# A change to a kernel

A Trainium2 kernel in raw Bass. Each change is traced through the code before it is run; then its result is given, and at the end why.

## The inputs

From the reference program:

~~~python
kernel_name = 'mk_xattn_ffn_d2_seqx_r8_1a2919'
~~~

The reference program's inputs, by name, type and shape:

~~~text
x: float32 [8, 128, 128]
ctx_1024: float32 [8, 120, 128]
mask_BxS2_bk0: bool [8, 120]
L0_xattn_Wv: float32 [8, 8]
L0_xattn_Wk: float32 [8, 8]
L0_xattn_Wq: float32 [8, 8]
L0_xattn_Wo: float32 [128, 128]
L0_xattn_bo: float32 [128]
L0_ffn_shared_up: float32 [2, 64, 128]
L0_ffn_shared_down: float32 [2, 128, 64]
L0_ffn_routed_up: float32 [16, 64, 128]
L0_ffn_routed_down: float32 [16, 128, 64]
L0_ffn_router_w: float32 [16, 128]
L1_xattn_Wq: float32 [128, 128]
L1_xattn_bq: float32 [128]
L1_xattn_Wk: float32 [128, 128]
L1_xattn_bk: float32 [128]
L1_xattn_Wv: float32 [128, 128]
L1_xattn_bv: float32 [128]
L1_xattn_Wo: float32 [128, 128]
L1_xattn_bo: float32 [128]
L1_ffn_q_node_w: float32 [15, 128]
L1_ffn_q_node_b: float32 [15]
L1_ffn_q_w1: float32 [16, 128, 64]
L1_ffn_q_b1: float32 [16, 64]
L1_ffn_q_w2: float32 [16, 64, 128]
L1_ffn_q_b2: float32 [16, 128]
L1_ffn_k_node_w: float32 [15, 128]
L1_ffn_k_node_b: float32 [15]
L1_ffn_k_w1: float32 [16, 128, 64]
L1_ffn_k_b1: float32 [16, 64]
L1_ffn_k_w2: float32 [16, 64, 128]
L1_ffn_k_b2: float32 [16, 128]
L1_ffn_v_node_w: float32 [15, 128]
L1_ffn_v_node_b: float32 [15]
L1_ffn_v_w1: float32 [16, 128, 64]
L1_ffn_v_b1: float32 [16, 64]
L1_ffn_v_w2: float32 [16, 64, 128]
L1_ffn_v_b2: float32 [16, 128]
~~~

## The kernel

This version passes the check below. Parts that the changes do not touch are left out, as marked.

~~~python
from contextlib import ExitStack
import concourse.bass as bass
from concourse import mybir
F32 = mybir.dt.float32
F32R = mybir.dt.float32r
F16 = mybir.dt.float16
BF16 = mybir.dt.bfloat16
U8 = mybir.dt.uint8
ALU = mybir.AluOpType
ACT = mybir.ActivationFunctionType
AX = mybir.AxisListType
B, T, D = 8, 128, 128
S2 = 120
HEADS, HD = 16, 8
BLOCKS, TILES = 4, 4
HALF = B // 2
NT = HALF * T
NK = HALF * S2
UNITS = B * TILES
VCOLS = 3 * HD + 1
EXPERTS, TOPK, PAIRS = 16, 4, 9
NETS, LEAVES, NODES, CHUNKS = 3, 16, 15, 8
UPB = NETS * CHUNKS
SEL = 64
EPS = 1e-5
SCALE = float(D) ** -0.5
NEG = -1e9
RING = 4
LAG0, LAG = 3, 2
CUTS, CUT = 6, 512
CUTS0, CUT0 = 3, 384
BIG = 2.0 ** 100
NORMS = ((0, 0), (0, 1), (1, 0), (1, 1), (2, 0), (3, 0), (2, 1), (3, 1))
C_ID, C_SX, C_BX, C_SK, C_BK, C_PART, C_LEAF, C_END = 0, 128, 129, 130, 131, 132, 135, 151
V_BK, V_BV, V_BQ, V_END = 0, 1, 2, 3
R_BO0, R_BO1, R_NB, R_END = 0, 128, 256, 256 + NETS * NODES
def build(nc: bass.Bass, x, ctx, ctxT, mask, consts, gsel, blockw, woT, up0, down0, router,
          attnw, cols, rows, w1, w2, nodew, leafb, out):
    stack = ExitStack()
    with stack:
        def sb(name, shape, dt=F32):
            return stack.enter_context(nc.sbuf_tensor(name, shape, dt))
        def sem(name):
            return stack.enter_context(nc.semaphore(name))
        bank = [stack.enter_context(nc.psum_tensor(f"bank{i}", [128, 512], F32)) for i in range(8)]
        TA, OUT = bank[0], bank[1]
        SC, SCT = (bank[2], bank[4]), (bank[3], bank[5])
        SIDE0, OTURN = bank[6], bank[7]
        UP, GATE, ACC = (bank[4], bank[5]), (bank[6], bank[3]), bank[7]
        FUP, FACC = bank[4:7], (bank[7], bank[3])
        TURN, SIDE, MIX = bank[0], bank[1], bank[2]
        c_sb = sb("c_sb", [128, C_END])
        ident = c_sb[:, C_ID:C_ID + 128]
        idb = sb("idb", [128, 128], BF16)
        gsel_sb = sb("gsel_sb", [48, PAIRS - 1, 128], BF16)
        x0 = sb("x0", [T, B, D])
        ctx_sb = sb("ctx_sb", [S2, B, D])
        ctxT_sb = sb("ctxT_sb", [D, B * S2])
        blockw_sb = sb("blockw_sb", [128, 3, 128])
        woT_sb = sb("woT_sb", [128, 128])
# ... lines 61 to 83 left out
        xh, xl = sb("xh", [D, 2, NT], F32R), sb("xl", [D, 2, NT], F32R)
        brep = sb("brep", [128, BLOCKS, 128])
        cvo = sb("cvo", [128, 128])
        xrep = sb("xrep", [T, BLOCKS * TILES, 4, HD])
        ring = sb("ring", [128, 2 * RING, NT], F32R)
        acth, actl = ring[:, 0:RING, :], ring[:, RING:2 * RING, :]
        usplit = ring[:, 0:2, :]
        kst = ring[:, 2:4, 0:BLOCKS * S2].rearrange("p i (j k) -> p i j k", j=BLOCKS)
        xst = ring[:, 4:6, :].rearrange("p i (j t) -> p i j t", j=BLOCKS)
        vparts = sb("vparts", [S2, B, HEADS, VCOLS], BF16)
        negmax = sb("negmax", [T, 4, BLOCKS], BF16)
        probs_buf = sb("probs_buf", [128, 3, BLOCKS * T])
        probT = probs_buf[0:S2, :, :]
        probh, probl = sb("probh", [S2, 3, BLOCKS * T], F16), sb("probl", [S2, 3, BLOCKS * T], F16)
        rden = sb("rden", [T, HEADS])
        osum = sb("osum", [T, D])
        onorm = sb("onorm", [T, D])
# ... lines 101 to 147 left out
        s_late, s_stored = sem("late_loaded"), sem("stored")
        s_idb, s_gsel, s_memset, s_selzero = sem("idb_ready"), sem("gsel_ready"), sem("memset_done"), sem("selrow_zeroed")
        s_fold, s_brep, s_cvo = sem("folded"), sem("brep_ready"), sem("cvo_ready")
        s_kraw, s_ksign, s_kst = sem("k_stack_raw"), sem("k_signed"), sem("k_stack")
        s_stats, s_mv, s_ve, s_rstd, s_xn = sem("stats"), sem("meanvar"), sem("vareps"), sem("rstd"), sem("xn")
        s_xrep, s_xraw, s_xsign, s_xst = sem("xrep"), sem("x_stack_raw"), sem("x_signed"), sem("x_stack")
        s_vp, s_xbo = sem("value_parts"), sem("xbo")
        s_sc, s_nm, s_sT, s_p, s_ph, s_pl, s_pv = (
            sem("scores"), sem("negmax"), sem("scoresT"), sem("probT"), sem("prob_hi"), sem("prob_lo"), sem("pv"))
        s_rd, s_on, s_onp, s_onT, s_y0, s_x1 = (
# ... lines 158 to 160 left out
        s_tp, s_xnT, s_xh, s_xl = sem("xn_transposed"), sem("xnT"), sem("xh"), sem("xl")
        s_lg, s_lsh, s_lex, s_gstep, s_gp, s_gTp, s_gT = (
            sem("logits"), sem("logits_shifted"), sem("logits_exp"), sem("gate_step"), sem("gate_parts"),
            sem("gateT_psum"), sem("gateT"))
        s_up, s_gb, s_ge, s_ga, s_ah, s_al, s_dn = (
            sem("moe_up"), sem("gate_spread"), sem("gelu"), sem("gated"), sem("act_hi"), sem("act_lo"), sem("moe_down"))
        s_yT, s_yb, s_x2 = sem("moe_yT"), sem("moe_y"), sem("x2")
        s_ck, s_ckr, s_vo, s_mk = sem("ctx_product"), sem("ctx_product_read"), sem("vo_ready"), sem("mask_step")
        s_as, s_am, s_ae, s_apT, s_aT, s_av, s_x3 = (
            sem("attn1_scores"), sem("attn1_step"), sem("attn1_exp"), sem("attn1_pT_psum"), sem("attn1_pT"),
            sem("attn1_out"), sem("x3"))
        s_lb, s_ns, s_tree, s_selrow, s_selp, s_selT = (
            sem("leaf_bias_step"), sem("node_scores"), sem("tree_step"), sem("selrow"), sem("selT_psum"), sem("selT"))
        s_fu, s_fh, s_fl, s_fd, s_net, s_qkv = (
            sem("ffn_up"), sem("ffn_hi"), sem("ffn_lo"), sem("ffn_down"), sem("net_out"), sem("net_taken"))
        s_vb, s_vn, s_ds, s_dm, s_de, s_dpT, s_dT, s_do, s_dr, s_out = (
            sem("v_back"), sem("v_rows"), sem("self_scores"), sem("self_step"), sem("self_exp"), sem("self_pT_psum"),
            sem("self_pT"), sem("self_out"), sem("self_rec"), sem("out_ready"))
        def out_bank(b):
            return TA if b == B - 1 else OTURN
        block = stack.enter_context(nc.Block())
        @block.sync
        def _(sp):
            sp.dma_start(blockw_sb[:, :, :], blockw).then_inc(s_early, 16)
            sp.dma_start(c_sb[:, :], consts).then_inc(s_early, 16)
            sp.dma_start(ctxT_sb[:, :], ctxT).then_inc(s_early, 16)
            sp.dma_start(woT_sb[:, :], woT).then_inc(s_early, 16)
            sp.dma_start(ctx_sb[:, :, :], ctx.rearrange("b s d -> s b d")).then_inc(s_ctx, 16)
            sp.dma_start(staged[:, UP0], up0).then_inc(s_w0, 16)
            sp.dma_start(staged[:, DOWN0], down0).then_inc(s_w0, 16)
            sp.wait_ge(s_lo0, 2 * CUTS0)
            sp.dma_start(staged[:, :], w1).then_inc(s_w1, 16)
            sp.wait_ge(s_lo1, CUTS)
            sp.dma_start(staged[:, :], w2).then_inc(s_w2, 16)
            for b in range(B):
                sp.wait_ge(s_out, b + 1)
                sp.dma_start(out[b, :, :], xres[:, b, :]).then_inc(s_stored, 16)
            sp.wait_ge(s_stored, 16 * B)
        @block.gpsimd
        def _(pool):
            def reciprocal_deviation(k):
                pool.wait_ge(s_mv, k + 1)
                pool.tensor_scalar(vareps[:, k, :], meanvar[:, k, :, 1], EPS, None, ALU.add).then_inc(s_ve, 1)
                pool.wait_ge(s_ve, k + 1)
                pool.tensor_tensor(rstd[:, k, :], vareps[:, k, :], minushalf[:, :], ALU.pow).then_inc(s_rstd, 1)
            def prob_lo(n):
                pool.wait_ge(s_ph, n + 1)
                if n >= 3:
                    pool.wait_ge(s_pv, n - 2)
                pool.tensor_tensor(probl[:, n % 3, :], probT[:, n % 3, :], probh[:, n % 3, :], ALU.subtract).then_inc(s_pl, 1)
            def xlo(k):
                pool.wait_ge(s_xh, k + 1)
                pool.tensor_tensor(xl[:, k % 2, :], xnT[:, :], xh[:, k % 2, :].bitcast(F32), ALU.subtract).then_inc(s_xl, 1)
            def moe_lo(m):
                pool.wait_ge(s_ah, m + 1)
                if m >= RING:
                    pool.wait_ge(s_dn, m - RING + 1)
                src = gated[:, m % RING, :] if m % PAIRS else gelu[:, m % 2, :]
                pool.tensor_tensor(actl[:, m % RING, :], src, acth[:, m % RING, :].bitcast(F32), ALU.subtract
                                   ).then_inc(s_al, 1)
            def w2_lo(k):
                pool.wait_ge(s_hi2, k + 1)
                c = slice(k * CUT, (k + 1) * CUT)
                pool.tensor_tensor(w2l[:, c], staged[:, c], w2h[:, c].bitcast(F32), ALU.subtract).then_inc(s_lo2, 1)
            pool.memset(minushalf[:, :], -0.5).then_inc(s_memset, 1)
            pool.memset(vparts[:, :, :, 3 * HD:VCOLS], 1.0).then_inc(s_memset, 1)
            pool.memset(selrow[:, :, 3, :, :], 0.0).then_inc(s_selzero, 1)
            pool.wait_ge(s_memset, 1)
            reciprocal_deviation(0)
            pool.wait_ge(s_early, 16 * 4)
            pool.tensor_copy(idb[:, :], ident).then_inc(s_idb, 1)
            reciprocal_deviation(1)
            for n in range(UNITS):
# ... lines 234 to 273 left out
        def _(act):
            act.dma_start(x0[:, :, :], x.rearrange("b t d -> t b d")).then_inc(s_x, 16)
            act.dma_start(rows_sb[:, :], rows.broadcast_to([128, R_END])).then_inc(s_mid, 16)
            act.dma_start(router_sb[:, :], router).then_inc(s_mid, 16)
            act.dma_start(attnw_sb[:, :, :], attnw).then_inc(s_mid, 16)
            act.dma_start(cols_sb[:, :], cols).then_inc(s_mid, 16)
            act.dma_start(mask_u8[:, :], mask.broadcast_to([128, B * S2])).then_inc(s_mid, 16)
            act.dma_start(gsel_f32, gsel).then_inc(s_mid, 16)
            act.dma_start(nodew_sb[:, :], nodew).then_inc(s_late, 16)
            act.dma_start(leafb_sb[:, :, :], leafb).then_inc(s_late, 16)
            def sign_x(b):
                act.wait_ge(s_xraw, b + 1)
                if b:
                    act.wait_ge(s_xst, b)
                act.activation(usplit[:, 0, :], TA[:, :], ACT.Identity, scale=c_sb[:, C_SX:C_SX + 1]).then_inc(s_xsign, 1)
            def sign_k(b):
                act.wait_ge(s_kraw, b + 1)
                if b:
                    act.wait_ge(s_kst, b)
                act.activation(usplit[:, 1, 0:BLOCKS * S2], TA[:, 0:BLOCKS * S2], ACT.Identity, scale=c_sb[:, C_SK:C_SK + 1]
                               ).then_inc(s_ksign, 1)
            def value_part(k):
                act.wait_ge(s_ctx, 16)
                if k:
                    act.wait_ge(s_vp, 2)
                src = ctx_sb if k == 0 else shared[0:S2, 4 * NT:6 * NT].rearrange("s (b d) -> s b d", b=B)
                act.activation(vparts[:, :, :, k * HD:(k + 1) * HD].rearrange("s b h e -> s (b h) e"),
                               src[:, :, :].rearrange("s b (h e) -> s (b h) e", e=HD), ACT.Copy).then_inc(s_vp, 1)
            def exp_unit(n):
                act.wait_ge(s_sT, n + 1)
                if n >= 3:
                    act.wait_ge(s_pl, n - 2)
                act.activation(probT[:, n % 3, :], SCT[n % 2][0:S2, :], ACT.Exp, scale=SCALE).then_inc(s_p, 1)
            def prob_hi(n):
                act.wait_ge(s_p, n + 1)
                if n >= 3:
                    act.wait_ge(s_pv, n - 2)
                act.activation(probh[:, n % 3, :], probT[:, n % 3, :], ACT.Copy).then_inc(s_ph, 1)
            def turn_out(b):
                act.wait_ge(s_onp, b + 1)
                if b:
                    act.wait_ge(s_y0, b)
                act.activation(onT[:, :], out_bank(b)[:, 0:T], ACT.Copy).then_inc(s_onT, 1)
            def context_product(i):
                act.wait_ge(s_ck, i + 1)
                if i == 0:
                    act.wait_ge(s_gsel, 1)
                    act.wait_ge(s_vp, 4)
                dst, bias = [(kT1, V_BK), (vT1, V_BV), (aK, None), (cB, None)][i // 2]
                h = i % 2
                kw = {} if bias is None else {"bias": cols_sb[:, bias:bias + 1]}
                act.activation(dst[:, h * NK:(h + 1) * NK], SIDE0[:, 0:NK], ACT.Identity, **kw).then_inc(s_ckr, 1)
            def split_x(k):
                q = (0, 1, 3, 5)[k]
                act.wait_ge(s_xnT, q + 1)
                if k >= 2:
                    act.wait_ge(s_up, PAIRS * (k - 1))
                act.activation(xh[:, k % 2, :], xnT[:, :], ACT.Copy).then_inc(s_xh, 1)
            def exp_logits(h):
                act.wait_ge(s_lsh, h + 1)
                act.activation(lexp[:, :, :], lshift[:, :, :], ACT.Exp).then_inc(s_lex, 1)
            def w0_hi(k):
                if k == 0:
                    act.wait_ge(s_w0, 32)
                hi, c = (up0h, down0h)[k // CUTS0], slice(k % CUTS0 * CUT0, (k % CUTS0 + 1) * CUT0)
                act.activation(hi[:, c], staged[:, k * CUT0:(k + 1) * CUT0], ACT.Copy).then_inc(s_hi0, 1)
            def w1_hi(k):
                if k == 0:
                    act.wait_ge(s_w1, 16)
                c = slice(k * CUT, (k + 1) * CUT)
                act.activation(w1h[:, c], staged[:, c], ACT.Copy).then_inc(s_hi1, 1)
            def w2_hi(k):
                if k == 0:
                    act.wait_ge(s_w2, 16)
                c = slice(k * CUT, (k + 1) * CUT)
                act.activation(w2h[:, c], staged[:, c], ACT.Copy).then_inc(s_hi2, 1)
            sign_x(0)
            sign_k(0)
            value_part(0)
            value_part(1)
            for n in range(UNITS):
                b, p = divmod(n, TILES)
                if p == 0 and b >= 2:
                    turn_out(b - 2)
                if p == 0 and b + 1 < B:
                    sign_x(b + 1)
                exp_unit(n)
                prob_hi(n)
                if p == 1 and b + 1 < B:
                    sign_k(b + 1)
                if 2 <= n < 2 + 2 * CUTS0:
                    w0_hi(n - 2)
                if 14 <= n < 14 + CUTS:
                    w1_hi(n - 14)
                if 26 <= n < 26 + CUTS:
                    w2_hi(n - 26)
                if 4 <= n < 12:
                    context_product(n - 4)
                if n == 26:
                    split_x(0)
                if n == 28:
                    exp_logits(0)
            turn_out(B - 2)
            def moe_hi(m):
                if m % PAIRS:
                    act.wait_ge(s_ga, m - m // PAIRS)
                else:
                    act.wait_ge(s_ge, m + 1)
                if m >= RING:
                    act.wait_ge(s_dn, m - RING + 1)
                src = gated[:, m % RING, :] if m % PAIRS else gelu[:, m % 2, :]
                act.activation(acth[:, m % RING, :], src, ACT.Copy).then_inc(s_ah, 1)
            def moe_gelu(m):
                act.wait_ge(s_up, m + 1)
                if m == 0:
                    act.wait_ge(s_lb, 10)
                if m >= 2 and (m - 2) % PAIRS:
                    act.wait_ge(s_ga, m - 2 - (m - 2) // PAIRS)
                elif m >= 2:
                    act.wait_ge(s_al, m - 1)
                act.activation(gelu[:, m % 2, :], UP[m % 2][:, :], ACT.Gelu).then_inc(s_ge, 1)
            def take_y(h):
                act.wait_ge(s_dn, PAIRS * (h + 1))
                if h:
                    act.wait_ge(s_yb, h)
                act.activation(yT[:, :], ACC[:, :], ACT.Copy).then_inc(s_yT, 1)
            def attn1_exp(h):
                act.wait_ge(s_am, 4 * h + 3)
                if h:
                    act.wait_ge(s_apT, h)
                for i in range(HALF):
                    act.activation(aexp[:, i, 0:S2], sc2[:, i * S2:(i + 1) * S2], ACT.Exp, bias=amax[:, i:i + 1],
                                   accum_out=asum[:, i:i + 1]).then_inc(s_ae, 1)
            def attn1_pT(h):
                act.wait_ge(s_apT, h + 1)
                if h:
                    act.wait_ge(s_av, h)
                act.activation(apT[0:S2, :, :].rearrange("p b t -> p (b t)"), TURN[0:S2, :], ACT.Copy).then_inc(s_aT, 1)
            def ffn_hi(m):
                act.wait_ge(s_fu, m + 1)
                if m >= RING:
                    act.wait_ge(s_fd, m - RING + 1)
                act.activation(acth[:, m % RING, :], FUP[m % 3][:, :], ACT.Relu).then_inc(s_fh, 1)
            def take_net(j):
                act.wait_ge(s_net, j + 1)
                if j == 3:
                    act.wait_ge(s_ds, 1)
                if j == 5:
                    act.wait_ge(s_vb, 1)
                act.activation(qkvT[:, j % 3, :], FACC[j % 2][:, :], ACT.Copy).then_inc(s_qkv, 1)
            def self_exp(h):
                act.wait_ge(s_dm, 2 * h + 2)
                for i in range(HALF):
                    act.activation(aexp[:, i, :], SIDE[:, i * T:(i + 1) * T], ACT.Exp, scale=SCALE, bias=amax[:, i:i + 1],
                                   accum_out=asum[:, i:i + 1]).then_inc(s_de, 1)
            def self_pT(h):
                act.wait_ge(s_dpT, h + 1)
                if h:
                    act.wait_ge(s_do, h)
                act.activation(apT[:, :, :].rearrange("p b t -> p (b t)"), TURN[:, :], ACT.Copy).then_inc(s_dT, 1)
# ... lines 434 to 461 left out
                ffn_hi(UPB + k)
                if k == 2:
                    take_net(2)
                if k >= CHUNKS and k % CHUNKS == 4:
                    take_net(3 + k // CHUNKS - 1)
                if k == 5:
                    self_exp(0)
                if k == 7:
                    self_pT(0)
                if k == 22:
                    self_exp(1)
            self_pT(1)
            take_net(5)
        @block.vector
        def _(dve):
            def ln_stats(k):
                l, h = NORMS[k]
                dve.wait_ge(*[(s_x, 16), (s_x1, HALF * (h + 1)), (s_x2, h + 1), (s_x3, HALF * (h + 1))][l])
                for i in range(HALF):
                    dve.bn_stats(stats[:, i, :], xs[l][:, HALF * h + i, :]).then_inc(s_stats, 1)
                dve.wait_ge(s_stats, HALF * (k + 1))
                for i in range(HALF):
                    last = dve.bn_aggr(meanvar[:, k, i, :], stats[:, i, :])
                last.then_inc(s_mv, 1)
            def normalize(k):
                l, h = NORMS[k]
                dve.wait_ge(s_rstd, k + 1)
                if k > 2:
                    dve.wait_ge(s_tp, k - 2)
                for i in range(HALF):
                    dve.tensor_scalar(xn[:, i, :], xs[l][:, HALF * h + i, :], meanvar[:, k, i, 0:1], rstd[:, k, i:i + 1],
                                      ALU.subtract, ALU.mult).then_inc(s_xn, 1)
            def take_xnT(q):
                dve.wait_ge(s_tp, q + 1)
                if q:
                    dve.wait_ge(*[(s_lg, 1), (s_lg, 2), (s_as, 1), (s_ns, 1), (s_as, 2)][q - 1])
                if q in (1, 2, 4):
                    dve.wait_ge(s_xl, {1: 1, 2: 2, 4: 3}[q])
                dve.tensor_copy(xnT[:, :], (SIDE0 if q == 0 else TURN)[:, :]).then_inc(s_xnT, 1)
            def repeat_x(b):
                k, i = divmod(b, HALF)
                dve.wait_ge(s_rstd, k + 1)
                if b:
                    dve.wait_ge(s_xraw, b)
                dve.tensor_scalar(xrep[:, :, :, :],
                                  x0[:, b, :].rearrange("t (g e) -> t g e", e=HD)[:, :, None, :].broadcast_to([T, 16, 4, HD]),
                                  meanvar[:, k, i, 0:1], rstd[:, k, i:i + 1], ALU.subtract, ALU.mult).then_inc(s_xrep, 1)
            def stack_x(b):
                dve.wait_ge(s_xsign, b + 1)
                if b >= 2:
                    dve.wait_ge(s_sT, 4 * b - 4)
                dve.scalar_tensor_tensor(xst[:, b % 2, :, :].rearrange("p j t -> p (j t)"), TA[:, :],
                                         c_sb[:, C_BX:C_BX + 1], usplit[:, 0, :].bitcast(F32), ALU.mult, ALU.add
                                         ).then_inc(s_xst, 1)
            def stack_k(b):
                dve.wait_ge(s_ksign, b + 1)
                if b >= 2:
                    dve.wait_ge(s_sT, 4 * b - 4)
                dve.scalar_tensor_tensor(kst[:, b % 2, :, :].rearrange("p j t -> p (j t)"), TA[:, 0:BLOCKS * S2],
                                         c_sb[:, C_BK:C_BK + 1], usplit[:, 1, 0:BLOCKS * S2].bitcast(F32), ALU.mult, ALU.add
                                         ).then_inc(s_kst, 1)
            def value_rest(k):
                dve.wait_ge(s_vp, 2 * k + 1)
                if k == 0:
                    dve.wait_ge(s_ctx, 16)
                res = shared[0:S2, 4 * NT:6 * NT].rearrange("s (g e) -> s g e", e=HD)
                src = ctx_sb[:, :, :].rearrange("s b (h e) -> s (b h) e", e=HD) if k == 0 else res
                parts = vparts[:, :, :, :].rearrange("s b h v -> s (b h) v")
                dst = res if k == 0 else parts[:, :, 2 * HD:3 * HD]
                dve.tensor_tensor(dst, src, parts[:, :, k * HD:(k + 1) * HD], ALU.subtract).then_inc(s_vp, 1)
            def max_unit(n):
                dve.wait_ge(s_sc, n + 1)
                if n >= 4:
                    dve.wait_ge(s_sT, n - 3)
                dve.tensor_reduce(negmax[:, n % 4, :], SC[n % 2][:, 0:BLOCKS * S2].rearrange("t (j k) -> t j k", k=S2),
                                  AX.X, ALU.max, negate=True).then_inc(s_nm, 1)
            def normalize_out(b):
                O = OUT[:, 0:HEADS * VCOLS].rearrange("t (h v) -> t h v", v=VCOLS)
# ... lines 540 to 546 left out
                dve.tensor_tensor(onorm[:, :].rearrange("t (h e) -> t h e", e=HD), osum[:, :].rearrange("t (h e) -> t h e", e=HD),
                                  rden[:, :, None].broadcast_to([T, HEADS, HD]), ALU.mult).then_inc(s_on, 1)
            def add_x1(b):
                dve.wait_ge(s_y0, b + 1)
                dve.wait_ge(s_xbo, 1)
                dve.tensor_tensor(xres[:, b, :], out_bank(b)[:, D:2 * D], xres[:, b, :], ALU.add).then_inc(s_x1, 1)
            def mask_scale():
                dve.wait_ge(s_mid, 16 * 6)
                dve.wait_ge(s_gsel, 1)
                dve.tensor_scalar(mscale[:, :], mask_u8[:, :], SCALE, None, ALU.mult).then_inc(s_mk, 1)
            def mask_negative():
                dve.tensor_scalar(mneg, mask_u8[:, :], -NEG, NEG, ALU.mult, ALU.add).then_inc(s_mk, 1)
            def mask_bias_scale():
                dve.wait_ge(s_ckr, 8)
                dve.wait_ge(s_mk, 2)
                dve.tensor_tensor(cmask[:, :], cB, mscale[:, :], ALU.mult).then_inc(s_mk, 1)
            def mask_bias_add():
                dve.wait_ge(s_mk, 3)
                dve.tensor_tensor(cmask[:, :], cmask[:, :], mneg, ALU.add).then_inc(s_mk, 1)
            def take_vo(h):
                dve.wait_ge(s_ck, 9 + h)
                dve.tensor_tensor(vo[:, HALF * h:HALF * (h + 1), :], SIDE0[0:S2, :].rearrange("s (b d) -> s b d", d=D),
                                  rows_sb[0:S2, None, R_BO1:R_BO1 + D].broadcast_to([S2, HALF, D]), ALU.add).then_inc(s_vo, 1)
            def gate_start(h):
                L = (SIDE0 if h == 0 else MIX)[:, 0:HALF * EXPERTS].rearrange("t (b e) -> t b e", e=EXPERTS)
                dve.wait_ge(s_lg, h + 1)
                dve.tensor_reduce(lmax[:, :], L, AX.X, ALU.max).then_inc(s_gstep, 1)
                dve.wait_ge(s_gstep, 17 * h + 1)
                if h:
                    dve.wait_ge(s_lex, h)
                dve.tensor_tensor(lshift[:, :, :], L, lmax[:, :, None].broadcast_to([T, HALF, EXPERTS]), ALU.subtract
                                  ).then_inc(s_lsh, 1)
            def gate_step(h, step):
                g0 = 17 * h
                if step == 0:
                    softmax_sum(h, g0)
                if step == 1:
                    four_largest(g0)
                if step == 2:
                    gate_off_top(g0)
                if step == 3:
                    gate_in_parts(h, g0)
            def softmax_sum(h, g0):
                dve.wait_ge(s_lex, h + 1)
                dve.tensor_reduce(lsum[:, :], lexp[:, :, :], AX.X, ALU.add).then_inc(s_gstep, 1)
                dve.wait_ge(s_gstep, g0 + 2)
                dve.reciprocal(lrec[:, :], lsum[:, :]).then_inc(s_gstep, 1)
                dve.wait_ge(s_gstep, g0 + 3)
                dve.tensor_tensor(probs[:, :, :], lexp[:, :, :], lrec[:, :, None].broadcast_to([T, HALF, EXPERTS]), ALU.mult
                                  ).then_inc(s_gstep, 1)
            def four_largest(g0):
                dve.wait_ge(s_gstep, g0 + 4)
                for i in range(HALF):
                    dve.max(top8[:, i, :], probs[:, i, :]).then_inc(s_gstep, 1)
                dve.wait_ge(s_gstep, g0 + 8)
                dve.memset(top8[:, :, TOPK:8], -1.0).then_inc(s_gstep, 1)
            def gate_off_top(g0):
                dve.wait_ge(s_gstep, g0 + 9)
                for i in range(HALF):
                    dve.match_replace(rest[:, i, :], top8[:, i, :], probs[:, i, :], 0.0).then_inc(s_gstep, 1)
                dve.wait_ge(s_gstep, g0 + 13)
                dve.tensor_tensor(gate[:, :, :], probs[:, :, :], rest[:, :, :], ALU.subtract).then_inc(s_gstep, 1)
# ... lines 609 to 619 left out
            def take_gateT(h):
                dve.wait_ge(s_gTp, h + 1)
                dve.tensor_copy(gT[:, h, :], (SIDE0 if h == 0 else MIX)[0:48, :].bitcast(BF16)[:, 0:NT]).then_inc(s_gT, 1)
            def moe_gated(m):
                r = m - m // PAIRS - 1
                dve.wait_ge(s_ge, m + 1)
                dve.wait_ge(s_gb, r + 1)
                if m >= RING:
                    dve.wait_ge(s_al, m - RING + 1)
                dve.tensor_tensor(gated[:, m % RING, :], gelu[:, m % 2, :], GATE[r % 2][:, :], ALU.mult).then_inc(s_ga, 1)
            def add_x2(h):
                dve.wait_ge(s_yb, h + 1)
                half = xres[:, HALF * h:HALF * (h + 1), :].rearrange("t b d -> t (b d)")
                dve.tensor_tensor(half, TURN[:, :], half, ALU.add).then_inc(s_x2, 1)
# ... lines 634 to 644 left out
            def add_x3(h):
                dve.wait_ge(s_ae, HALF * (h + 1))
                dve.reciprocal(arec[:, :], asum[:, :]).then_inc(s_am, 1)
                dve.wait_ge(s_am, 4 * h + 4)
                dve.wait_ge(s_av, h + 1)
                for i in range(HALF):
                    b = HALF * h + i
                    dve.scalar_tensor_tensor(xres[:, b, :], MIX[:, i * T:(i + 1) * T], arec[:, i:i + 1], xres[:, b, :],
                                             ALU.mult, ALU.add).then_inc(s_x3, 1)
            def leaf_part(k):
                if k == 0:
                    dve.wait_ge(s_late, 32)
                else:
                    dve.wait_ge(s_lb, 2)
                src = sres[:, :, :] if k else leafb_sb[:, :, :]
                dve.tensor_copy(spart[:, k, :, :], src).then_inc(s_lb, 1)
                dve.wait_ge(s_lb, 2 * k + 1)
                dve.tensor_tensor(spart[:, 2, :, :] if k else sres[:, :, :], src, spart[:, k, :, :], ALU.subtract).then_inc(s_lb, 1)
            def leaf_merge(k):
                part = spart[:, k, :, :].rearrange("p a n -> p (a n)")
                merged = scomb[:, :, :].rearrange("p a n -> p (a n)")
                take = c_sb[:, C_PART + k:C_PART + k + 1]
                dve.wait_ge(s_lb, 4 + k)
                if k == 0:
                    dve.tensor_scalar(merged, part, take, None, ALU.mult).then_inc(s_lb, 1)
                else:
                    dve.scalar_tensor_tensor(merged, part, take, merged, ALU.mult, ALU.add).then_inc(s_lb, 1)
            def leaf_down():
                dve.wait_ge(s_lb, 7)
                dve.tensor_copy(ldown[:, :, :], scomb[:, :, 64:192]).then_inc(s_lb, 1)
            def leaf_up(a):
                dve.tensor_tensor(lup[:, a, :, :], scomb[:, a, None, 0:64].broadcast_to([128, LEAVES, 64]),
                                  c_sb[:, C_LEAF:C_LEAF + LEAVES, None].broadcast_to([128, LEAVES, 64]), ALU.mult
                                  ).then_inc(s_lb, 1)
            def route(h):
# ... lines 680 to 705 left out
            def take_selT(h):
                dve.wait_ge(s_selp, h + 1)
                dve.tensor_copy(selT[:, h, :, :], SIDE[:, :].bitcast(BF16).rearrange("p (a t) -> p a t", a=2)).then_inc(s_selT, 1)
            def ffn_lo(m):
                dve.wait_ge(s_fh, m + 1)
                if m >= RING:
                    dve.wait_ge(s_fd, m - RING + 1)
                dve.scalar_tensor_tensor(actl[:, m % RING, :], FUP[m % 3][:, :], 0.0, acth[:, m % RING, :].bitcast(F32),
                                         ALU.max, ALU.subtract).then_inc(s_fl, 1)
            def self_v(h):
                dve.wait_ge(s_vb, h + 1)
                if h:
                    dve.wait_ge(s_do, h)
                dve.tensor_copy(vnat[:, :, :].rearrange("t b d -> t (b d)"), TURN[:, :]).then_inc(s_vn, 1)
            def self_max(h):
                dve.wait_ge(s_ds, h + 1)
                dve.tensor_reduce(dmax[:, :], SIDE[:, :].rearrange("t (b k) -> t b k", k=T), AX.X, ALU.max).then_inc(s_dm, 1)
                dve.wait_ge(s_dm, 2 * h + 1)
                dve.tensor_scalar(amax[:, :], dmax[:, :], -SCALE, None, ALU.mult).then_inc(s_dm, 1)
            def self_rec(h):
                dve.wait_ge(s_de, HALF * (h + 1))
                dve.reciprocal(arec[:, :], asum[:, :]).then_inc(s_dr, 1)
            def self_out(h):
                dve.wait_ge(s_dr, h + 1)
                dve.wait_ge(s_do, h + 1)
                for i in range(HALF):
                    b = HALF * h + i
                    dve.scalar_tensor_tensor(xres[:, b, :], MIX[:, i * T:(i + 1) * T], arec[:, i:i + 1], xres[:, b, :],
                                             ALU.mult, ALU.add).then_inc(s_out, 1)
            ln_stats(0)
            dve.wait_ge(s_fold, 2)
            dve.tensor_copy(brep[:, :, :].rearrange("p j (t c e) -> p (j t) c e", t=TILES, c=4),
                            OUT[:, 0:D].rearrange("p (g e) -> p g e", e=HD)[:, :, None, :].broadcast_to([128, 16, 4, HD])
                            ).then_inc(s_brep, 1)
            dve.tensor_copy(cvo[:, :], OUT[:, D:2 * D]).then_inc(s_cvo, 1)
            repeat_x(0)
            stack_x(0)
            stack_k(0)
            ln_stats(1)
            value_rest(0)
            value_rest(1)
            repeat_x(1)
            for n in range(UNITS):
                b, p = divmod(n, TILES)
                max_unit(n)
                if p == 0 and b + 1 < B:
                    stack_x(b + 1)
                if p == 1 and b >= 2:
                    add_x1(b - 2)
                if p == 2 and b + 1 < B:
                    stack_k(b + 1)
                if p == 2 and b:
                    normalize_out(b - 1)
                if p == 3 and b + 2 < B:
                    repeat_x(b + 2)
                if n == 6:
                    mask_scale()
                if n == 7:
                    mask_negative()
                if n == 13:
                    mask_bias_scale()
                if n == 15:
                    mask_bias_add()
                if n in (14, 16):
# ... lines 770 to 778 left out
                if n == 21:
                    ln_stats(2)
                if n == 23:
                    normalize(2)
# ... lines 783 to 793 left out
            for m in range(2 * PAIRS):
# ... lines 795 to 798 left out
                if m == 2:
                    add_x1(B - 1)
                    ln_stats(3)
                if m == 3:
                    normalize(3)
# ... lines 804 to 812 left out
                if m == PAIRS + 4:
                    add_x2(0)
                    ln_stats(4)
                if m == PAIRS + 6:
                    normalize(4)
# ... lines 818 to 820 left out
            add_x3(0)
            ln_stats(5)
            normalize(5)
            take_xnT(3)
            route(0)
            take_selT(0)
            for k in range(UPB):
# ... lines 828 to 830 left out
                if k == 3:
                    ln_stats(6)
                if k == 5:
                    normalize(6)
# ... lines 835 to 840 left out
                if k == 13:
                    ln_stats(7)
                if k == 15:
                    normalize(7)
# ... lines 845 to 856 left out
                    self_rec(0)
                if k == 8:
                    self_out(0)
                if k == 20:
                    self_max(1)
            self_rec(1)
            self_v(1)
            self_out(1)
        @block.tensor
        def _(pe):
            def split_product(dst, w, x_, w_cols, first, last):
                (wh, wl), (x_hi, x_lo) = w, x_
                pe.matmul(dst, wl[:, w_cols], x_hi, start=first, stop=False)
                pe.matmul(dst, wh[:, w_cols], x_lo, start=False, stop=False)
                return pe.matmul(dst, wh[:, w_cols], x_hi, start=False, stop=last)
            def turn_x(b):
                pe.wait_ge(s_xrep, b + 1)
                if b:
                    pe.wait_ge(s_kst, b)
                rep = xrep[:, :, :, :].rearrange("t g c e -> t (g c e)")
                for j in range(BLOCKS):
                    last = pe.transpose(TA[:, j * T:(j + 1) * T], rep[:, j * 128:(j + 1) * 128], ident)
                last.then_inc(s_xraw, 1)
            def raise_k(b):
                pe.wait_ge(s_brep, 1)
                pe.wait_ge(s_xst, b + 1)
                for j in range(BLOCKS):
                    last = pe.matmul(TA[:, j * S2:(j + 1) * S2], brep[:, j, :], ctxT_sb[:, b * S2:(b + 1) * S2],
                                     start=True, stop=True)
                last.then_inc(s_kraw, 1)
            def keys(p, j, b):
                return kst[32 * p:32 * p + 32, b % 2, j, :]
            def queries(p, j, b):
                return xst[32 * p:32 * p + 32, b % 2, j, :]
            def scores(n):
                b, p = divmod(n, TILES)
                pe.wait_ge(s_xst, b + 1)
                pe.wait_ge(s_kst, b + 1)
                if n >= 2:
                    pe.wait_ge(s_nm, n - 1)
                for j in range(BLOCKS):
                    last = pe.matmul(SC[n % 2][:, j * S2:(j + 1) * S2], queries(p, j, b), keys(p, j, b), start=True, stop=True,
                                     tile_position=(32 * p, 0))
                last.then_inc(s_sc, 1)
            def scoresT(n):
                b, p = divmod(n, TILES)
                pe.wait_ge(s_nm, n + 1)
                if n >= 2:
                    pe.wait_ge(s_p, n - 1)
                for j in range(BLOCKS):
                    pe.matmul(SCT[n % 2][0:S2, j * T:(j + 1) * T], negmax[:, n % 4, j:j + 1].broadcast_to([T, S2]), idb[:, :],
                              start=(j == 0), stop=False, skip_group_check=True)
                for j in range(BLOCKS):
                    last = pe.matmul(SCT[n % 2][0:S2, j * T:(j + 1) * T], keys(p, j, b), queries(p, j, b),
                                     start=False, stop=True, tile_position=(32 * p, 0), skip_group_check=True)
                last.then_inc(s_sT, 1)
            def values(n):
                b, p = divmod(n, TILES)
                pe.wait_ge(s_ph, n + 1)
                pe.wait_ge(s_pl, n + 1)
                if n == 0:
                    pe.wait_ge(s_vp, 4)
                    pe.wait_ge(s_memset, 2)
                    pe.wait_ge(s_cvo, 1)
                if p == 0 and b:
                    pe.wait_ge(s_rd, 2 * b)
                for j in range(BLOCKS):
                    h = BLOCKS * j + p
                    dst = OUT[:, h * VCOLS:(h + 1) * VCOLS]
                    pe.matmul(dst, probl[:, n % 3, j * T:(j + 1) * T], vparts[:, b, h, :], start=True, stop=False)
                    last = pe.matmul(dst, probh[:, n % 3, j * T:(j + 1) * T], vparts[:, b, h, :], start=False, stop=True)
                last.then_inc(s_pv, 1)
            def turn_out(b):
                pe.wait_ge(s_on, b + 1)
                if b == B - 1:
                    pe.wait_ge(s_kst, B)
                elif b:
                    pe.wait_ge(s_x1, b)
                pe.transpose(out_bank(b)[:, 0:T], onorm[:, :], ident).then_inc(s_onp, 1)
            def project_out(b):
                pe.wait_ge(s_onT, b + 1)
                pe.matmul(out_bank(b)[:, D:2 * D], onT[:, :], cvo[:, :], start=True, stop=True).then_inc(s_y0, 1)
            def context_product(i):
                h = i % 2
                if i:
                    pe.wait_ge(s_ckr, i)
                lhsT, rhs = [(attnw_sb[:, 1, :], ctxT_sb), (attnw_sb[:, 2, :], ctxT_sb), (attnw_sb[:, 0, :], kT1),
                             (cols_sb[:, V_BQ:V_BQ + 1].broadcast_to([128, 128]), kT1)][i // 2]
                pe.matmul(SIDE0[:, 0:NK], lhsT, rhs[:, h * NK:(h + 1) * NK], start=True, stop=True).then_inc(s_ck, 1)
            def context_values(h):
                pe.wait_ge(s_ckr, 8)
                if h:
                    pe.wait_ge(s_vo, h)
                for i in range(HALF):
                    b = HALF * h + i
                    last = pe.matmul(SIDE0[0:S2, i * D:(i + 1) * D], vT1[:, b * S2:(b + 1) * S2], attnw_sb[:, 3, :],
                                     start=True, stop=True)
                last.then_inc(s_ck, 1)
            def turn_xn(q):
                pe.wait_ge(s_xn, HALF * (q + 1))
                pe.wait_ge(*[(s_vo, 2), (s_x1, B), (s_xnT, 2), (s_aT, 1), (s_xnT, 4), (s_aT, 2)][q])
                for i in range(HALF):
                    last = pe.transpose((SIDE0 if q == 0 else TURN)[:, i * T:(i + 1) * T], xn[:, i, :], ident)
                last.then_inc(s_tp, 1)
            def logits(h):
                pe.wait_ge(s_xnT, h + 1)
                for i in range(HALF):
                    last = pe.matmul((SIDE0 if h == 0 else MIX)[:, i * EXPERTS:(i + 1) * EXPERTS], xnT[:, i * T:(i + 1) * T],
                                     router_sb[:, :], start=True, stop=True)
                last.then_inc(s_lg, 1)
            def gateT(h):
                pe.wait_ge(s_gp, h + 1)
                for i in range(HALF):
                    last = pe.transpose((SIDE0 if h == 0 else MIX)[0:48, :].bitcast(BF16)[:, i * T:(i + 1) * T],
                                        gparts[:, i, :, :].rearrange("t s e -> t (s e)"), idb[:, :])
                last.then_inc(s_gTp, 1)
            def moe_up(m):
                h, c = divmod(m, PAIRS)
                if c == 0:
                    pe.wait_ge(s_xl, h + 1)
                if m >= 2:
                    pe.wait_ge(s_ge, m - 1)
                split_product(UP[m % 2][:, :], (up0h, up0l), (xh[:, h, :], xl[:, h, :]), slice(c * 128, (c + 1) * 128), True, True
                              ).then_inc(s_up, 1)
            def moe_gate(m):
                r = m - m // PAIRS - 1
                if m % PAIRS == 1:
                    pe.wait_ge(s_gT, m // PAIRS + 1)
                if r >= 2:
                    pe.wait_ge(s_ga, r - 1)
                pe.matmul(GATE[r % 2][:, :], gsel_sb[:, m % PAIRS - 1, :], gT[:, m // PAIRS, :], start=True, stop=True
                          ).then_inc(s_gb, 1)
            def moe_down(m):
                h, c = divmod(m, PAIRS)
                pe.wait_ge(s_al, m + 1)
                if c == 0:
                    pe.wait_ge(*((s_yT, h) if h else (s_x1, B - 1)))
                split_product(ACC[:, :], (down0h, down0l), (acth[:, m % RING, :], actl[:, m % RING, :]),
                              slice(c * 128, (c + 1) * 128), c == 0, c == PAIRS - 1).then_inc(s_dn, 1)
            def turn_y(h):
                pe.wait_ge(s_yT, h + 1)
                pe.wait_ge(s_xnT, 2 * h + 2)
                for i in range(HALF):
                    last = pe.transpose(TURN[:, i * T:(i + 1) * T], yT[:, i * T:(i + 1) * T], ident)
                last.then_inc(s_yb, 1)
# ... lines 1002 to 1010 left out
            def attn1_pT(h):
                pe.wait_ge(s_ae, HALF * (h + 1))
                for i in range(HALF):
                    last = pe.transpose(TURN[0:S2, i * T:(i + 1) * T], aexp[:, i, 0:S2], ident)
                last.then_inc(s_apT, 1)
            def attn1_values(h):
                pe.wait_ge(s_aT, h + 1)
                pe.wait_ge(*((s_x3, HALF * h) if h else (s_gT, 2)))
                for i in range(HALF):
                    b = HALF * h + i
                    last = pe.matmul(MIX[:, i * T:(i + 1) * T], apT[0:S2, i, :], vo[:, b, :], start=True, stop=True)
                last.then_inc(s_av, 1)
            def node_scores(h):
                pe.wait_ge(s_xnT, 4 + 2 * h)
                pe.wait_ge(s_late, 32)
                pe.wait_ge(s_am, 4 * h + 1)
                for i in range(HALF):
                    last = pe.matmul(SIDE[:, i * NETS * NODES:(i + 1) * NETS * NODES], xnT[:, i * T:(i + 1) * T],
                                     nodew_sb[:, :], start=True, stop=True)
                last.then_inc(s_ns, 1)
            def turn_sel(h):
                pe.wait_ge(s_selrow, h + 1)
                pe.wait_ge(s_selzero, 1)
                for a in range(2):
                    for i in range(HALF):
                        last = pe.transpose(SIDE[:, :].bitcast(BF16)[:, a * NT + i * T:a * NT + (i + 1) * T],
                                            selrow[:, i, 2 * a:2 * a + 2, :, :].rearrange("t n s l -> t (n s l)"), idb[:, :])
                last.then_inc(s_selp, 1)
            def net_rows(net):
                return slice(SEL * (net % 2), SEL * (net % 2) + SEL), net // 2
            def ffn_up(m):
                h, k = divmod(m, UPB)
# ... lines 1043 to 1055 left out
                up_ = FUP[m % 3]
                split_product(up_[:, :], (w1h, w1l), (xh[:, h, :], xl[:, h, :]), slice(k * 128, (k + 1) * 128), True, False)
                pe.matmul(up_[:, :], lup[rows_, a, 2 * c:2 * c + 2, :].rearrange("r l e -> r (l e)"), selT[rows_, h, a, :],
                          start=False, stop=True).then_inc(s_fu, 1)
            def ffn_down(m):
                h, k = divmod(m, UPB)
# ... lines 1062 to 1068 left out
                if c == 0:
                    pe.wait_ge(*((s_qkv, j - 1) if j >= 2 else (s_yT, 2) if j == 0 else (s_ga, 2 * (PAIRS - 1))))
                split_product(acc[:, :], (w2h, w2l), (acth[:, m % RING, :], actl[:, m % RING, :]), slice(k * 128, (k + 1) * 128),
                              c == 0, False).then_inc(s_fd, 1)
                if c == CHUNKS - 1:
                    pe.matmul(acc[:, :], ldown[rows_, a, :], selT[rows_, h, a, :], start=False, stop=True).then_inc(s_net, 1)
            def self_turn_v(h):
                pe.wait_ge(s_qkv, NETS * (h + 1))
                pe.wait_ge(*((s_dT, 2) if h else (s_xnT, 6)))
                for i in range(HALF):
                    last = pe.transpose(TURN[:, i * T:(i + 1) * T], qkvT[:, 2, i * T:(i + 1) * T], ident)
                last.then_inc(s_vb, 1)
            def self_scores(h):
                pe.wait_ge(s_qkv, NETS * h + 2)
                pe.wait_ge(*((s_de, HALF) if h else (s_selT, 2)))
                for i in range(HALF):
                    last = pe.matmul(SIDE[:, i * T:(i + 1) * T], qkvT[:, 0, i * T:(i + 1) * T], qkvT[:, 1, i * T:(i + 1) * T],
                                     start=True, stop=True)
                last.then_inc(s_ds, 1)
            def self_pT(h):
                pe.wait_ge(s_de, HALF * (h + 1))
                pe.wait_ge(s_vn, 1)
                for i in range(HALF):
                    last = pe.transpose(TURN[:, i * T:(i + 1) * T], aexp[:, i, :], ident)
                last.then_inc(s_dpT, 1)
            def self_values(h):
                pe.wait_ge(s_dT, h + 1)
                pe.wait_ge(s_vn, h + 1)
                pe.wait_ge(*((s_out, HALF) if h else (s_x3, B)))
                for i in range(HALF):
                    last = pe.matmul(MIX[:, i * T:(i + 1) * T], apT[:, i, :], vnat[:, i, :], start=True, stop=True)
                last.then_inc(s_do, 1)
            pe.wait_ge(s_early, 16 * 4)
            pe.matmul(OUT[:, 0:D], blockw_sb[:, 1, :], blockw_sb[:, 0, :], start=True, stop=True).then_inc(s_fold, 1)
            pe.matmul(OUT[:, D:2 * D], blockw_sb[:, 2, :], woT_sb[:, :], start=True, stop=True).then_inc(s_fold, 1)
            turn_x(0)
            raise_k(0)
            scores(0)
            pe.wait_ge(s_idb, 1)
            for n in range(UNITS):
                b, p = divmod(n, TILES)
                if p == 0 and b + 1 < B:
                    turn_x(b + 1)
                if n + 1 < UNITS:
                    scores(n + 1)
                scoresT(n)
                if n >= 2:
                    values(n - 2)
                if p == 0 and b >= 2:
                    project_out(b - 2)
                if p == 1 and b + 1 < B:
                    raise_k(b + 1)
                if p == 3 and b:
                    turn_out(b - 1)
                if n == 4:
# ... lines 1124 to 1133 left out
            pe.wait_ge(s_lo0, 2 * CUTS0)
            pe.wait_ge(s_nm, UNITS)
            pe.wait_ge(s_p, UNITS)
            for m in range(2 * PAIRS + LAG0):
# ... lines 1138 to 1264 left out
def kernel(**inputs):
# ... lines 1266 to 1271 left out
    for name, a in _layout(inputs).items():
        arrays[f"in_{name}_dram"] = a
        args.append(nc.dram_tensor(f"in_{name}_dram", a.shape, _mybir.dt.from_np(a.dtype), kind="ExternalInput").ap())
    args.append(nc.dram_tensor("out_0_dram", (B, T, D), _mybir.dt.from_np(_np.dtype("float32")), kind="ExternalOutput").ap())
# ... lines 1276 to 1279 left out
~~~

## The check

Each version is built for the chip and then run in the instruction-level simulator with its race detector on. The run must end, and the outputs must be finite and agree with the reference within bounds. A version can fail by a data race, a semaphore race, a deadlock, NaN or inf, wrong values, a read of memory that it has not written, or a refusal by the build. The simulator fills memory that was never written with NaN and refuses most reads of bytes that still belong to an earlier tile. The race detector takes semaphore waits and drains, with what follows from them, as order. Queue order serves between TensorE's matmuls and transposes, except in the row-tile case below; on another engine it does not order a compute instruction's write after an earlier compute instruction's read, whatever the distance. It also counts as data races, when nothing orders them, two engines on one PSUM bank and 32-partition quadrant, reads included; two matmuls from different row tiles of one tiling mode into one bank and quadrant; and two Pool instructions in which different Q7 cores both read or both write the same 16 partitions, the cores being counted from each operand's start partition. A wait on an engine's compute instruction covers its earlier compute instructions. Most reads of SBUF or PSUM bytes last written under another tensor's name are refused, padding included.

## Change 1, to the kernel above

~~~diff
--- before.py
+++ after.py
@@ -25,6 +25,7 @@
 EPS = 1e-5
 SCALE = float(D) ** -0.5
 NEG = -1e9
+WARM = 2
 RING = 4
 LAG0, LAG = 3, 2
 CUTS, CUT = 6, 512
@@ -176,6 +177,8 @@
         s_vb, s_vn, s_ds, s_dm, s_de, s_dpT, s_dT, s_do, s_dr, s_out = (
             sem("v_back"), sem("v_rows"), sem("self_scores"), sem("self_step"), sem("self_exp"), sem("self_pT_psum"),
             sem("self_pT"), sem("self_out"), sem("self_rec"), sem("out_ready"))
+        def key_bank(b):
+            return TA if b else OTURN
         def out_bank(b):
             return TA if b == B - 1 else OTURN
         block = stack.enter_context(nc.Block())
@@ -290,7 +293,7 @@
                 act.wait_ge(s_kraw, b + 1)
                 if b:
                     act.wait_ge(s_kst, b)
-                act.activation(usplit[:, 1, 0:BLOCKS * S2], TA[:, 0:BLOCKS * S2], ACT.Identity, scale=c_sb[:, C_SK:C_SK + 1]
+                act.activation(usplit[:, 1, 0:BLOCKS * S2], key_bank(b)[:, 0:BLOCKS * S2], ACT.Identity, scale=c_sb[:, C_SK:C_SK + 1]
                                ).then_inc(s_ksign, 1)
             def value_part(k):
                 act.wait_ge(s_ctx, 16)
@@ -347,10 +350,9 @@
                     act.wait_ge(s_w2, 16)
                 c = slice(k * CUT, (k + 1) * CUT)
                 act.activation(w2h[:, c], staged[:, c], ACT.Copy).then_inc(s_hi2, 1)
+            value_part(0)
+            sign_k(0)
             sign_x(0)
-            sign_k(0)
-            value_part(0)
-            value_part(1)
             for n in range(UNITS):
                 b, p = divmod(n, TILES)
                 if p == 0 and b >= 2:
@@ -359,6 +361,8 @@
                     sign_x(b + 1)
                 exp_unit(n)
                 prob_hi(n)
+                if n == 0:
+                    value_part(1)
                 if p == 1 and b + 1 < B:
                     sign_k(b + 1)
                 if 2 <= n < 2 + 2 * CUTS0:
@@ -477,6 +481,8 @@
             def ln_stats(k):
                 l, h = NORMS[k]
                 dve.wait_ge(*[(s_x, 16), (s_x1, HALF * (h + 1)), (s_x2, h + 1), (s_x3, HALF * (h + 1))][l])
+                if k:
+                    dve.wait_ge(s_mv, k)
                 for i in range(HALF):
                     dve.bn_stats(stats[:, i, :], xs[l][:, HALF * h + i, :]).then_inc(s_stats, 1)
                 dve.wait_ge(s_stats, HALF * (k + 1))
@@ -517,7 +523,7 @@
                 dve.wait_ge(s_ksign, b + 1)
                 if b >= 2:
                     dve.wait_ge(s_sT, 4 * b - 4)
-                dve.scalar_tensor_tensor(kst[:, b % 2, :, :].rearrange("p j t -> p (j t)"), TA[:, 0:BLOCKS * S2],
+                dve.scalar_tensor_tensor(kst[:, b % 2, :, :].rearrange("p j t -> p (j t)"), key_bank(b)[:, 0:BLOCKS * S2],
                                          c_sb[:, C_BK:C_BK + 1], usplit[:, 1, 0:BLOCKS * S2].bitcast(F32), ALU.mult, ALU.add
                                          ).then_inc(s_kst, 1)
             def value_rest(k):
@@ -733,21 +739,21 @@
                     dve.scalar_tensor_tensor(xres[:, b, :], MIX[:, i * T:(i + 1) * T], arec[:, i:i + 1], xres[:, b, :],
                                              ALU.mult, ALU.add).then_inc(s_out, 1)
             ln_stats(0)
+            ln_stats(1)
             dve.wait_ge(s_fold, 2)
             dve.tensor_copy(brep[:, :, :].rearrange("p j (t c e) -> p (j t) c e", t=TILES, c=4),
                             OUT[:, 0:D].rearrange("p (g e) -> p g e", e=HD)[:, :, None, :].broadcast_to([128, 16, 4, HD])
                             ).then_inc(s_brep, 1)
             dve.tensor_copy(cvo[:, :], OUT[:, D:2 * D]).then_inc(s_cvo, 1)
             repeat_x(0)
+            stack_k(0)
+            repeat_x(1)
             stack_x(0)
-            stack_k(0)
-            ln_stats(1)
-            value_rest(0)
-            value_rest(1)
-            repeat_x(1)
             for n in range(UNITS):
                 b, p = divmod(n, TILES)
                 max_unit(n)
+                if n < 2:
+                    value_rest(n)
                 if p == 0 and b + 1 < B:
                     stack_x(b + 1)
                 if p == 1 and b >= 2:
@@ -872,6 +878,7 @@
             def turn_x(b):
                 pe.wait_ge(s_xrep, b + 1)
                 if b:
+                    pe.wait_ge(s_xst, b)
                     pe.wait_ge(s_kst, b)
                 rep = xrep[:, :, :, :].rearrange("t g c e -> t (g c e)")
                 for j in range(BLOCKS):
@@ -879,9 +886,10 @@
                 last.then_inc(s_xraw, 1)
             def raise_k(b):
                 pe.wait_ge(s_brep, 1)
-                pe.wait_ge(s_xst, b + 1)
+                if b:
+                    pe.wait_ge(s_xst, b + 1)
                 for j in range(BLOCKS):
-                    last = pe.matmul(TA[:, j * S2:(j + 1) * S2], brep[:, j, :], ctxT_sb[:, b * S2:(b + 1) * S2],
+                    last = pe.matmul(key_bank(b)[:, j * S2:(j + 1) * S2], brep[:, j, :], ctxT_sb[:, b * S2:(b + 1) * S2],
                                      start=True, stop=True)
                 last.then_inc(s_kraw, 1)
             def keys(p, j, b):
@@ -900,9 +908,14 @@
                 last.then_inc(s_sc, 1)
             def scoresT(n):
                 b, p = divmod(n, TILES)
-                pe.wait_ge(s_nm, n + 1)
                 if n >= 2:
                     pe.wait_ge(s_p, n - 1)
+                if n == 0:
+                    pe.wait_ge(s_vp, 4)
+                    pe.wait_ge(s_memset, 2)
+                for _ in range(WARM):
+                    pe.matmul(SCT[n % 2][:, 0:HEADS * VCOLS], idb[0:S2, :], vparts[:, 0, :, :].rearrange("s h v -> s (h v)"), start=True, stop=True)
+                pe.wait_ge(s_nm, n + 1)
                 for j in range(BLOCKS):
                     pe.matmul(SCT[n % 2][0:S2, j * T:(j + 1) * T], negmax[:, n % 4, j:j + 1].broadcast_to([T, S2]), idb[:, :],
                               start=(j == 0), stop=False, skip_group_check=True)
@@ -1101,8 +1114,8 @@
             pe.wait_ge(s_early, 16 * 4)
             pe.matmul(OUT[:, 0:D], blockw_sb[:, 1, :], blockw_sb[:, 0, :], start=True, stop=True).then_inc(s_fold, 1)
             pe.matmul(OUT[:, D:2 * D], blockw_sb[:, 2, :], woT_sb[:, :], start=True, stop=True).then_inc(s_fold, 1)
+            raise_k(0)
             turn_x(0)
-            raise_k(0)
             scores(0)
             pe.wait_ge(s_idb, 1)
             for n in range(UNITS):
~~~

### Trace

1. Hunks, in order.
 - `WARM = 2` is a new constant.
 - `key_bank(b)` gives `OTURN` (bank 7) for b = 0 and `TA` (bank 0) otherwise. `sign_k`, `stack_k` and `raise_k` use it.
 - The Scalar prologue becomes `value_part(0)`, `sign_k(0)`, `sign_x(0)`. `value_part(1)` moves into the loop, at n = 0, after `exp_unit(n)` and `prob_hi(n)`.
 - `ln_stats(k)` gains `dve.wait_ge(s_mv, k)` for k > 0 (buffer `stats`).
 - The Vector prologue now runs `ln_stats(1)` early, then `repeat_x(0)`, `stack_k(0)`, `repeat_x(1)`, `stack_x(0)`. `value_rest(0)` and `value_rest(1)` move into the loop after `max_unit(n)` for n < 2.
 - `turn_x(b)` gains a wait on `s_xst`; `raise_k(0)` loses its own.
 - `scoresT(n)` moves its `s_nm` wait down, gains waits `s_vp >= 4` and `s_memset >= 2` at n = 0, and issues two warm matmuls into `SCT[n % 2]`.
 - The PE prologue puts `raise_k(0)` before `turn_x(0)`.

2. Bank 7 for the first keys. `raise_k(0)` waits `s_brep` 1 and writes 480 columns of `OTURN`. `sign_k(0)` waits `s_kraw` 1 and reads it. `stack_k(0)` waits `s_ksign` 1, so the Scalar read has completed before the Vector read of the same bank. The next writer of `OTURN` is `turn_out(0)` at n = 7, long after the PE has waited `s_kst` 1 in `scores(0)`. That orders the bank.

3. `TA` without the old alternation at b = 0. Does `turn_x(1)` overwrite it while it is being read? `turn_x(0)` fills it, `sign_x(0)` reads after `s_xraw` 1, and `stack_x(0)` reads after `s_xsign` 1 and raises `s_xst` to 1. The added `pe.wait_ge(s_xst, b)` in `turn_x(1)` covers both reads. `raise_k(1)` still waits `s_xst` 2, and `turn_x(2)` waits `s_xst` 2 and `s_kst` 2. `usplit[:, 0, :]` and `usplit[:, 1, ...]` are separate, and `sign_x(1)` waits `s_xst` 1 before rewriting its half.

4. `ln_stats(1)` directly after `ln_stats(0)`: the second set of `bn_stats` writes `stats`, which the first `bn_aggr` set reads. The last `bn_aggr` raises `s_mv` to 1, and `dve.wait_ge(s_mv, k)` with k = 1 waits for it. A wait on that instruction covers the earlier three. `meanvar[:, 0]` and `meanvar[:, 1]` are distinct.

5. Prologue progress. The Vector engine finishes both `ln_stats` with `s_mv` 2; Pool's two `reciprocal_deviation` calls take `s_rstd` to 2. `brep` and `cvo` are copied after `s_fold` 2. `repeat_x(0)` gives `s_xrep` 1. The PE runs `raise_k(0)`, then `turn_x(0)`. Scalar runs `value_part(0)` (`s_vp` 0 to 1), `sign_k(0)`, `sign_x(0)`. Vector runs `stack_k(0)`, `repeat_x(1)` (which needs `s_rstd` 1 and `s_xraw` 1), then `stack_x(0)`. `scores(0)` then has `s_xst` 1 and `s_kst` 1. No engine sticks here.

6. PE loop, n = 0: `turn_x(1)` needs `s_xrep` 2, `s_xst` 1 and `s_kst` 1, all met. `scores(1)` is block 0, unit 1, and its `s_nm` wait only applies from n = 2. It raises `s_sc` to 2. `scoresT(0)` then reaches `pe.wait_ge(s_vp, 4)`, before any matmul that could raise `s_sT`.

7. Who brings `s_vp` to 4? The printed increments are `value_part(0)`, `value_rest(0)`, `value_part(1)`, `value_rest(1)`, one each. Their waits form a chain: `value_rest(0)` needs 1, `value_part(1)` needs 2 (`if k: act.wait_ge(s_vp, 2)`), and `value_rest(1)` needs 3 (`2 * k + 1`). The Pool loop and other places are left out in part, but nothing printed points to a fifth increment, and these waits count exactly four.

8. Scalar at n = 0: `p == 0`, `b + 1 < B`, so `sign_x(1)` waits `s_xraw` 2 and `s_xst` 1; both arrive. Next is `exp_unit(0)`, with `act.wait_ge(s_sT, n + 1)`, that is `s_sT >= 1`. Only `scoresT(0)` raises `s_sT`, by `last.then_inc(s_sT, 1)`. `value_part(1)` stands behind `exp_unit(0)` and `prob_hi(0)` in the same instruction stream. A sequencer wait holds what follows it, so `value_part(1)` is not issued before `s_sT` 1.

9. Could Vector supply the missing counts? At n = 0 it runs `max_unit(0)` on `s_sc` 1, `value_rest(0)` takes `s_vp` to 2, and `stack_x(1)` runs once `s_xsign` is 2. At n = 1, `max_unit(1)` has `s_sc` 2, and `value_rest(1)` waits `s_vp` 3. That third increment is `value_part(1)`. So `s_vp` rests at 2: the PE waits for 4, Scalar waits for `s_sT` 1 and Vector waits for `s_vp` 3. The cycle PE → Scalar → PE is closed on every schedule. Before the change, `value_part(1)` and both `value_rest` calls stood ahead of the loops, and the count of 4 was first needed by the PE in `values(0)`, at n = 2.

10. The warm matmuls in themselves: `idb[0:S2, :]` is a bf16 stationary operand of 120 rows by 128 columns, and the moving operand is 120 × 400 in bf16. The output is 128 × 400 fp32, 1600 bytes, inside one 2 KiB bank. The Trainium skill's PSUM page says one matmul output must fit one bank. The next group in `SCT` opens with `start=(j == 0)`, clearing the written bits over the bank in the quadrants it covers. From n = 2 the wait `s_p >= n - 1` precedes the warm write, covering `exp_unit(n - 2)`'s read. `idb` is waited for before the loop. Nothing illegal appears, but these matmuls are what brought in the early `s_vp` wait.

11. Anything earlier than the hang? The accesses reached before it (`OTURN`, `TA`, `usplit`, `stats`, `vparts` columns 0 to 7 against Pool's memset of column 24) were closed above or touch different bytes. Before the stall `value_rest(0)` reads `ctx_sb` and `vparts` under `s_vp` 1 and `s_ctx` 16, writing its part of `shared`; its first use there matches the earlier order. The forecast is therefore a deadlock in the first unit: `scoresT(0)` waits for `s_vp` 4, while the third increment is queued behind `exp_unit(0)`, which waits for `scoresT(0)`.

Verdict before the run: it deadlocks (chance of passing: 2 in 100).

### Result

The version deadlocked.

~~~text
DeadlockException: Deadlock detected!
simulate(): machine quiescent with 12 timeline(s) still parked — deadlock:
  Core 0: PE waits for ACT, ACT waits for PE.
  Core 0: PE is stuck at I-1765 (EventSemaphore, just before kernel.py:917): value_parts (Sem128) is 2 and must be >= 4. ACT I-337 (Activation, kernel.py:303) would add 1, but comes 3 instructions after I-332, where ACT is stuck; 1 more instruction would add to it.
  Core 0: ACT is stuck at I-332 (Activation, kernel.py:309): scoresT (Sem132) is 0 and must be >= 1. PE I-1776 (Matmult, kernel.py:923) would add 1, but comes 10 instructions after I-1765, where PE is stuck; 31 more instructions would add to it.
  Core 0: SP is stuck at I-60 (DMACopy, kernel.py:195): w0_lo (Sem144) is 0 and must be >= 6. PL I-113 (TensorTensor, kernel.py:249) would add 1, but comes 10 instructions after I-97, where PL is stuck; 5 more instructions wou
~~~

## Trying a fix

Step 9 found this cycle. PE at I-1765 holds value_parts at 2, needing 4; ACT's I-337, the third increment, stands behind I-332, waiting for scoresT 1. The SP line, cut off, follows from it. Moving value_part(1) before exp_unit(0) keeps every warm matmul.

~~~diff
--- before.py
+++ after.py
@@ -360,8 +360,8 @@
                 if p == 0 and b + 1 < B:
                     sign_x(b + 1)
+                if n == 0:
+                    value_part(1)
                 exp_unit(n)
                 prob_hi(n)
-                if n == 0:
-                    value_part(1)
                 if p == 1 and b + 1 < B:
                     sign_k(b + 1)
~~~

value_part(1) now needs only s_vp 2, from value_rest(0) after max_unit(0). scores(1) precedes scoresT(0) on the PE, so max_unit(1) and value_rest(1) can run and bring s_vp to 4. stack_x(1) between them needs sign_x(1), still ahead of value_part(1). No count changes. The risk is a second fault hidden behind the early stall, in the warm writes to SCT or in left-out lines; the printed waits cover the visible accesses. Chance of passing: 88 in 100.

The patched version passed the check.

The run confirms that the patched version ends with correct values and no reported race, warm matmuls included; it was not run on a chip. The patch cures the cycle but gives up deferring `value_part(1)` past `exp_unit(0)`. Starting the waits and warm matmuls at n = 1 would keep that, untried. "needs only s_vp 2" omits `act.wait_ge(s_ctx, 16)`, already met in `value_part(0)`. The cause's remark on SP rests on Pool's left-out loop, so it is likely only.

## Why change 1 failed

The deciding rule comes from the code's waits: an increment queued behind a wait on its own engine cannot meet another engine's wait that must pass first. A chip would hang too: the hang page of the Trainium skill names an unsatisfiable set of semaphore waits as a cause (not run).

The trace in hindsight. The verdict before the run was right. Steps 6 to 9 decided it and hold. Step 7 left room for a fifth increment of `s_vp` in left-out lines; the message's "1 more instruction would add to it", read with the one it names, fits `value_part(1)` and `value_rest(1)` and makes four in all. The warm matmuls of step 10 were not reached in the failing run; the patched version issues them in every unit and passes, which bears that step out. Steps 2 to 4, on `OTURN`, `TA` and `stats`, fit the patched version, which keeps those edits.

To carry over. When a wait is added, list the increments that its count needs and check that none is queued, on its own engine, behind a wait that only an instruction after the added wait can meet, directly or through other engines, above all when the change also moves one of those increments later. A wait that instructions ahead of the added wait can meet does no harm.
